# A change to a kernel

A Trainium2 kernel in raw Bass. Each change is traced through the code before it is run; then its result is given, and at the end why.

## The inputs

From the reference program:

~~~python
kernel_name = 'mk_gps_d1_gnn_r64_01d85c'
~~~

The reference program's inputs, by name, type and shape:

~~~text
x: float32 [50000, 256]
src: int32 [12500]
dst: int32 [12500]
edge_attr_64: float32 [12500, 64]
edge_weight: float32 [12500]
node_type_100: int32 [50000]
L0_gnn_embed_table: float32 [100, 256]
L0_gnn_W_dist: float32 [64, 256]
L0_gnn_b_dist: float32 [256]
L0_gnn_W_comb: float32 [512, 256]
L0_gnn_b_comb: float32 [256]
L0_mix_t: float32 [4]
L0_mix_w_qkv: float32 [256, 384]
L0_mix_mem_kv: float32 [2, 4, 32, 4]
L0_mix_w_out: float32 [128, 256]
L0_mix_b_out: float32 [256]
L0_mix_g_out: float32 [256]
L0_mix_g_pre: float32 [256]
L0_ffn_attention_mask: float32 [8, 1, 1, 64]
L0_ffn_wr: float32 [256, 1]
L0_ffn_br: float32 [1]
L0_ffn_w1: float32 [256, 1024]
L0_ffn_b1: float32 [1024]
L0_ffn_w2: float32 [1024, 256]
L0_ffn_b2: float32 [256]
~~~

## The kernel

This version passes the check below. Parts that the changes do not touch are left out, as marked.

~~~python
from contextlib import ExitStack
import numpy as np
import concourse.bass as bass
from concourse import mybir
F32 = mybir.dt.float32
BF16 = mybir.dt.bfloat16
F16 = mybir.dt.float16
I32 = mybir.dt.int32
ALU = mybir.AluOpType
ACT = mybir.ActivationFunctionType
AX = mybir.AxisListType
P = 128
J = 4
BLOCK = P * J
LN_EPS = 1e-5
# ... lines 16 to 19 left out
class Step:
# ... lines 21 to 26 left out
    def of(self, scale, per):
        here = self.base // per * scale
        return here if self.i is None else self.i * (4 // per * scale) + here
# ... lines 30 to 32 left out
    def ring(self, k):
        return self.base % k
    def within(self, count):
        return self.i is not None or 0 <= self.base < count
# ... lines 37 to 46 left out
def graph_layer(nc, a, out):
    x_d = a["x"]
    N, C = x_d.shape
    E = a["src"].shape[0]
    RBF = a["edge_attr_64"].shape[1]
    HID = a["L0_mix_w_out"].shape[0]
    HEADS = a["L0_mix_mem_kv"].shape[1]
    DH = HID // HEADS
    MEM = a["L0_mix_mem_kv"].shape[3]
    SPECIES = a["L0_gnn_embed_table"].shape[0]
    FF = a["L0_ffn_w1"].shape[1]
    NB = -(-N // BLOCK)
    COLS = NB * J
    TAIL = (N - (NB - 1) * BLOCK) // J
    NT = -(-E // P)
# ... lines 62 to 68 left out
    FK = FF // P
# ... lines 70 to 72 left out
    with ctx:
        def sb(name, shape, dt=F32):
            return ctx.enter_context(nc.sbuf_tensor(name, shape, dt))
        def sem(name):
            return ctx.enter_context(nc.semaphore(name))
# ... lines 78 to 80 left out
        bias_tmp = sb("bias_tmp", [P, 3, C], BF16)
        before = sb("before", [P, P])
# ... lines 83 to 89 left out
        wk_s = sb("wk_s", [P, 2, 2, P], BF16)
        wq_s = sb("wq_s", [P, 2, 2, P], BF16)
        wc_s = sb("wc_s", [P, 2, 2, C], BF16)
        w1_s = sb("w1_s", [P, 2, 2, FF], BF16)
        w2_s = sb("w2_s", [P, 2, FK, C], BF16)
# ... lines 95 to 98 left out
        bias_b = sb("bias_b", [P, 3, C], BF16)
# ... lines 100 to 111 left out
        stat2 = sb("stat2", [P, COLS, 4])
# ... lines 113 to 116 left out
        area = sb("area", [P, AREA])
# ... lines 118 to 131 left out
        la = Layout()
# ... lines 133 to 148 left out
        attr = la(NT, RBF)
        ends = la(2, NT, dt=I32)
        dst_f = la(NT)
        dst_p = la(NT)
        dst_c = la(NT)
# ... lines 154 to 161 stand in the diff
        rank = la(COLS)
        rk = la(3, NB)
        slot_i = la(COLS, dt=I32)
# ... lines 165 to 178 left out
        st_qkv = la(2, 3 * P)
        st_comb = la(2, C)
        g_pre = la(2)
# ... lines 182 to 189 stand in the diff
        ctx_t = la(P)
        lb = Layout()
        lb(4, J, C)
        xn = lb(2, J, C)
        s_b = lb(4, J, C)
        ag = lb(2, J, C)
        xs_b = lb(2, 2, 2, BLOCK, dt=BF16)
        q_e = lb(2, BLOCK)
        q_t = lb(2, BLOCK)
        q_max = lb(2, 16)
        q_sum = lb(2, 16)
        q_inv = lb(2, 16)
        sq_junk = lb(J, C)
        dot_junk = lb(J, C)
        sumsq = lb(4, J)
# ... lines 205 to 211 stand in the diff
        idx_b = lb(4, J, dt=I32)
        lt = Layout()
        w_all = lt(COLS)
        t_cmp = lt(COLS)
        t_cmp3 = lt(3, COLS)
        t_gt = lt(COLS)
        t_eq = lt(COLS)
        t_sel = lt(COLS)
# ... lines 220 to 225 left out
        t_fi = lt(NB, dt=I32)
        j_pat = lt(COLS)
        hot5 = lt(COLS, 3, REL, dt=BF16)
        hot_l = lt(2, J, P, dt=BF16)
        part = lt(REL, NB)
        part2 = lt(REL, NB)
        blk512 = lt(NB)
        part_t = lt(REL, P)
# ... lines 234 to 239 stand in the diff
        g_r = lc(4, J, C)
        par = lc(4, J, 4)
        ln_c = lc(2, J, C)
        xs_c = lc(2, 2, 2, BLOCK, dt=BF16)
        h_f = lc(4, BLOCK)
        h_s = lc(2, 2, FK, BLOCK, dt=BF16)
# ... lines 246 to 250 left out
        constants_ready = sem("constants_ready")
        pool_init = sem("pool_init")
        dve_init = sem("dve_init")
        weights_in = sem("weights_in")
# ... lines 255 to 264 stand in the diff
        hot_ready = sem("hot_ready")
        hot_used = sem("hot_used")
        counted = sem("counted")
# ... lines 268 to 322 left out
        q_exp = sem("q_exp")
        q_sums = sem("q_sums")
        q_scaled = sem("q_scaled")
        qt_ps = sem("qt_ps")
        qt_ready = sem("qt_ready")
        mix_ready = sem("mix_ready")
        sumsq_ready = sem("sumsq_ready")
# ... lines 330 to 335 stand in the diff
        ln_step = sem("ln_step")
        o_ready = sem("o_ready")
# ... lines 338 to 363 left out
        y_half = sem("y_half")
        y_ps = sem("y_ps")
# ... lines 366 to 383 stand in the diff
            n = rows_of(s)
            rows = s.n * BLOCK
            return t[bass.ds(rows, n * J), :].rearrange("(p j) c -> p j c", j=J)
        LOOP_A = (4, 4 + (NB - 6 - 4) // 4 * 4)
# ... lines 388 to 394 stand in the diff
            def load(dst, src, spread=False):
                sp.dma_start(dst, src, allow_slow_non_contiguous=spread).then_inc(weights_in, 16)
            sp.wait_ge(pool_init, 5)
            n_full = FULL_LANES * NT
            for k, name in enumerate(("dst", "src")):
                sp.dma_start(ends[0:FULL_LANES, k], a[name][0:n_full].rearrange("(p t) -> p t", t=NT)).then_inc(edges_in, 16)
                sp.dma_start(ends[FULL_LANES:FULL_LANES + 1, k, 0:LAST_LANE], a[name][n_full:E].rearrange("(p t) -> p t", p=1)).then_inc(edges_in, 16)
            sp.dma_start(cut[0:FULL_LANES, :], a["edge_weight"][0:n_full].rearrange("(p t) -> p t", t=NT)).then_inc(edges_in, 16)
            sp.dma_start(cut[FULL_LANES:FULL_LANES + 1, 0:LAST_LANE], a["edge_weight"][n_full:E].rearrange("(p t) -> p t", p=1)).then_inc(edges_in, 16)
# ... lines 404 to 410 left out
            for k, name in enumerate(("L0_gnn_b_comb", "L0_mix_b_out", "L0_ffn_b2")):
                load(st_bias[:, k, :], a[name].rearrange("(o n) -> o n", o=1).to_broadcast([P, C]))
            load(gout_r[:], a["L0_mix_g_out"].rearrange("(o n) -> o n", o=1).to_broadcast([P, C]))
            load(wr_r[:], a["L0_ffn_wr"].rearrange("n o -> o n").to_broadcast([P, C]))
            load(br_c[:], a["L0_ffn_br"].rearrange("(o n) -> o n", o=1).to_broadcast([P, 1]))
            load(b1_c[:], a["L0_ffn_b1"].rearrange("(m p) -> p m", p=P), spread=True)
            load(mem_k[:], a["L0_mix_mem_kv"][0].rearrange("h d m -> (h d) m"))
            load(mem_v[:], a["L0_mix_mem_kv"][1].rearrange("h d m -> (h d) m"))
            part112 = FULL_LANES // 16 * 16
# ... lines 420 to 427 stand in the diff
            def load_a(s):
                if s.within(NB):
                    wait(sp, normed, (s - 3).n)
                    sp.dma_start(x_r[0:rows_of(s), s.ring(4)], x_block(x_d, s)).then_inc(x_in[s.ring(4)], 16)
            run_steps(sp, 0, NB - 1, *LOOP_A, load_a)
            sp.wait_ge(stage_a_done, 1)
            def traffic_b(s):
                ld, st = s + 3, s - 6
                if ld.within(NB):
                    wait(sp, u_ready, (ld - 3).n)
                    sp.dma_start(x_r[0:rows_of(ld), ld.ring(4)], x_block(x_d, ld)).then_inc(xb_in[ld.ring(4)], 16)
                if st.within(NB):
                    wait(sp, o_ready, (st + 1).n)
# ... lines 441 to 446 stand in the diff
            g = nc.gpsimd
            g.iota(ends[:, 0], pattern=[[0, NT]], base=N, channel_multiplier=0).then_inc(pool_init, 1)
            g.memset(cut, 0.0).then_inc(pool_init, 1)
            g.iota(ends[:, 1], pattern=[[0, NT]], base=0, channel_multiplier=0).then_inc(pool_init, 1)
# ... lines 451 to 458 left out
            g.memset(ones[:], 1.0).then_inc(constants_ready, 1)
            pool.wait_ge(constants_ready, 1)
# ... lines 461 to 463 left out
            g.affine_select(out=same_head[:].rearrange("p (h d) -> p h d", d=DH), in_=ones[:].rearrange("p (h d) -> p h d", d=DH),
                            compare_op=ALU.is_ge, fill=0.0, base=0, pattern=[[-DH, HEADS], [0, DH]], channel_multiplier=1).then_inc(constants_ready, 1)
# ... lines 466 to 492 stand in the diff
            pool.wait_ge(slots_stored, 16)
            pool.wait_ge(table_zeroed, 16)
            def step_a(s):
                nxt = s + 2
                if nxt.ring(2) == 0 and nxt.within(NB):
                    k = nxt.ring(4) // 2
                    wait(pool, pow_in_ready, nxt.of(1, 2) + 1)
                    g.tensor_tensor(pow_out[:, k], pow_in[:, k], half_neg[:].rearrange("p (a b) -> p a b", a=2), ALU.pow).then_inc(pow_ready, 1)
                t = s + 2
                if t.within(NT):
                    k = t.ring(4)
                    wait(pool, ends_ready, t.n + 1)
                    wait(pool, emb_in[k], t.of(16, 4))
                    wait(pool, lead_step, (t - 3).of(4, 1))
                    g.indirect_dma_start(kind_c[:, k:k + 1], None, a["node_type_100"].rearrange("(n o) -> n o", o=1),
                                         bass.IndirectOffsetOnAxis(ap=end_c[:, k, 1:2], axis=0), bounds_check=N - 1, oob_is_err=False).then_inc(kinds_in[k], 16)
                    g.indirect_dma_start(slot_c[:, k:k + 1], None, slot_tab,
                                         bass.IndirectOffsetOnAxis(ap=end_c[:, k, 0:1], axis=0), bounds_check=NB * BLOCK - 1, oob_is_err=False).then_inc(slots_in[k], 16)
                t = s + 1
                if t.within(NT):
                    k = t.ring(4)
                    wait(pool, kinds_in[k], t.of(16, 4) + 16)
                    wait(pool, msg_ready, (t - 3).n)
                    g.indirect_dma_start(emb[:, k], None, a["L0_gnn_embed_table"],
                                         bass.IndirectOffsetOnAxis(ap=kind_c[:, k:k + 1], axis=0), bounds_check=SPECIES - 1, oob_is_err=False).then_inc(emb_in[k], 16)
                t = s - 2
                if t.within(NT):
                    wait(pool, contrib_ready, t.n + 1)
                    wait(pool, added, t.of(16, 1))
# ... lines 522 to 524 left out
            pool.wait_ge(added, 16 * NT)
            pool.wait_ge(stage_a_done, 1)
            def step_b(s):
                t = s + 1
                if t.within(NB):
# ... lines 530 to 534 left out
                    for j in range(J):
                        g.indirect_dma_start(ag[:, k, j], None, agg_tab, bass.IndirectOffsetOnAxis(ap=idx_b[:, t.ring(4), j:j + 1], axis=0),
                                             bounds_check=TABLE - 1, oob_is_err=False).then_inc(ag_in[k], 16)
                if s.within(NB):
                    n, k = rows_of(s), s.ring(2)
# ... lines 540 to 558 stand in the diff
            def step_c(s):
                t = s + 2
                if t.within(NC):
                    k = t.ring(4)
                    wait(pool, cols_c, t.n + 1)
                    wait(pool, scattered[k], t.of(16 * J, 4))
                    for j in range(J):
                        g.indirect_dma_start(g_r[:, k, j], None, out, bass.IndirectOffsetOnAxis(ap=row_c[:, k, j:j + 1], axis=0),
# ... lines 567 to 579 left out
        @block.scalar
        def _(act):
            sc = nc.scalar
# ... lines 583 to 597 stand in the diff
                    n = rows_of(b)
                    wait(act, et_ready, b.n + 1)
                    wait(act, sums_ready, (b - 1).n)
                    sc.copy(e_n[0:n, b.ring(2)], psum[3][0:n, :]).then_inc(en_ready, 1)
                if s.within(NB):
                    n = rows_of(s)
# ... lines 604 to 610 left out
                if t.within(NT):
                    wait(act, attr_tr, t.n + 1)
                    wait(act, filter_ready, (t - 1).n)
                    sc.copy(attr_t[0:RBF, t.ring(2)], psum[5][0:RBF, 0:P]).then_inc(attr_t_ready, 1)
                b = s + 1
                if b.within(NB):
                    n, k4, h = rows_of(b), b.ring(4), b.ring(2) * J
                    pr = pair[:, k4 // 2]
                    wait(act, scale_step, b.of(5, 2) + 5)
                    wait(act, x_in[k4], b.of(16, 4) + 16)
# ... lines 621 to 625 left out
                if t.within(NT):
                    wait(act, merged, t.n + 1)
                    sc.copy(msg_t[:, t.ring(2)], psum[6][:, 0:C]).then_inc(merged_t, 1)
                b = s - 1
                if b.within(NB):
# ... lines 631 to 636 left out
                    sc.activation(decay[:, k:k + 1], run_max[:, (k - 1) % 4:(k - 1) % 4 + 1], ACT.Exp, bias=neg_max[:, k:k + 1]).then_inc(exp_ready, 1)
                t = s - 1
                if t.within(NT):
                    wait(act, contrib_ps, t.n + 1)
                    wait(act, added, (t - 1).of(16, 1))
                    sc.copy(contrib[:, t.ring(2)], psum[6][:, C:2 * C]).then_inc(contrib_ready, 1)
            run_steps(act, -1, NB + 1, *LOOP_A, step_a)
            act.wait_ge(g_step, 2)
            sc.activation(mem_e, mem_k[:], ACT.Exp, bias=neg_max[:, (NB - 1) % 4:(NB - 1) % 4 + 1], accum_out=small[:, 8:9]).then_inc(g_act, 1)
            def step_b(s):
                b = s - 3
                if b.within(NB):
# ... lines 649 to 651 left out
                    sc.copy(q_t[:, b.ring(2)].rearrange("p (j r) -> p j r", j=J)[:, :, 0:n], psum[3][:].rearrange("p (j r) -> p j r", j=J)[:, :, 0:n]).then_inc(qt_ready, 1)
# ... lines 653 to 661 left out
                if b.within(NB):
                    n, k = rows_of(b), b.ring(2)
                    wait(act, xb_in[b.ring(4)], b.of(16, 4) + 16)
# ... lines 665 to 670 left out
                if b.within(NB):
                    n, k = rows_of(b), b.ring(2)
                    wait(act, qmax_step, 2 * b.n + 2)
                    for j in range(J):
                        col = b.n * J + j
                        ins = sc.activation(q_e[0:n, k, j * P:(j + 1) * P], q_e[0:n, k, j * P:(j + 1) * P], ACT.Exp,
                                            scale=inv_rms[0:n, bass.ds(col, 1)])
                    ins.then_inc(q_exp, 1)
                b = s - 3
                if b.within(NB):
                    n = rows_of(b)
                    wait(act, mix_ready, b.n + 1)
                    for j in range(J):
                        ins = sc.activation(sq_junk[0:n, j], psum[6 + j // 2][0:n, j % 2 * C:(j % 2 + 1) * C], ACT.Square,
                                            accum_out=sumsq[0:n, b.ring(4), j:j + 1])
                    ins.then_inc(sumsq_ready, 1)
                b = s - 6
                if b.within(NB):
                    n, k = rows_of(b), b.ring(2)
                    wait(act, factors_ready, b.n + 1)
                    wait(act, o_stored[k], b.of(16, 2))
# ... lines 692 to 698 stand in the diff
                        wait(act, h_ps, s.of(FK, 1) + m + 1)
                        wait(act, h_lo, s.of(FK, 1) + m - 3)
                        sc.activation(h_f[:, m % 4], psum[2 + m % 4][:], ACT.Gelu_apprx_tanh, bias=b1_c[:, m:m + 1]).then_inc(h_act, 1)
                b = s + 1
                if b.within(NC):
                    wait(act, ct_ready, b.n + 1)
                    wait(act, h_ps, (b - 1).of(FK, 1))
# ... lines 706 to 710 left out
        def _(dve):
            v = nc.vector
            def split(parts, whole, done=None):
                v.tensor_copy(parts[0], whole).then_inc(dve_init, 1)
                split.count += 1
                dve.wait_ge(dve_init, split.count)
# ... lines 717 to 719 left out
            def chain(ins):
                ins.then_inc(dve_init, 1)
                split.count += 1
                dve.wait_ge(dve_init, split.count)
            def ranks(mask, rank_out, tmp, turn):
# ... lines 725 to 728 left out
                v.tensor_tensor_scan(tmp[:, 1], ones[:, 0:1].to_broadcast([P, NB]), psum[5][:, 0:NB], 0.0, ALU.mult, ALU.add).then_inc(rank_step, 1)
                dve.wait_ge(rank_step, 6 * turn - 5)
                v.tensor_tensor(tmp[:, 2], tmp[:, 1], psum[5][:, 0:NB], ALU.subtract).then_inc(rank_step, 1)
# ... lines 732 to 748 left out
            dve.wait_ge(constants_ready, 3)
# ... lines 750 to 756 left out
            chain(v.tensor_scalar(ei[:, 2], ends[:, 0], 3, None, ALU.bitwise_and))
            chain(v.tensor_tensor(ei[:, 1], ei[:, 1], ei[:, 2], ALU.bitwise_or))
            v.tensor_copy(dst_f, ends[:, 0])
# ... lines 760 to 774 stand in the diff
            chain(v.tensor_scalar(count, rank, FAR, None, ALU.subtract))
            chain(v.tensor_tensor(count, count, touched, ALU.mult))
            v.tensor_scalar(agg_row[:], count, FAR, None, ALU.add)
            v.tensor_copy(slot_i, rank).then_inc(slots_ready, 1)
            dve.wait_ge(weights_in, 16 * N_WEIGHTS)
# ... lines 780 to 785 left out
            def step_a(s):
# ... lines 787 to 800 left out
                if t.within(NT):
# ... lines 802 to 805 left out
                    v.tensor_scalar(diag[:, k], ident[:], dst_f[:, bass.ds(t.n, 1)], None, ALU.mult).then_inc(edge_cols, 1)
# ... lines 807 to 811 left out
                if t.within(NT):
                    wait(dve, kinds_in[t.ring(4)], t.of(16, 4))
                    wait(dve, slots_in[t.ring(4)], t.of(16, 4))
                    v.tensor_copy(end_c[:, t.ring(4)], ends[:, :, bass.ds(t.n, 1)].rearrange("p a o -> p (a o)")).then_inc(ends_ready, 1)
# ... lines 816 to 820 left out
                if first:
                    k, at, cols = b.ring(4) // 2, b.of(5, 2), bass.ds(b.n * J, 2 * J)
                    pr = pair[:, k]
                    wait(dve, pow_ready, b.of(1, 2) + 1)
# ... lines 825 to 829 left out
                    wait(dve, scale_step, at + 3)
                    v.tensor_tensor(pr[:, 9], pr[:, 8], pow_out[:, k, 1], ALU.mult).then_inc(scale_step, 1)
                    v.tensor_copy(shift[:, cols], pr[:, 8]).then_inc(scale_step, 1)
                q = s + 2
                stats = q.ring(2) == 0 and q.within(NB)
                if stats:
                    kq, at = q.ring(4) // 2, q.of(5, 2)
                    pq = pair[:, kq]
                    for h in range(2):
                        b = q + h
                        n = rows_of(b)
                        wait(dve, x_in[b.ring(4)], b.of(16, 4) + 16)
# ... lines 842 to 853 left out
                if stats:
                    wait(dve, stats_step, at + 1)
# ... lines 856 to 861 left out
                if edges:
                    wait(dve, dst_row, t.n + 1)
                    wait(dve, merged, (t - 1).n)
                    v.tensor_scalar(equal[:, k], psum[7][:, 0:P], dst_f[:, bass.ds(t.n, 1)], None, ALU.is_equal).then_inc(equal_ready, 1)
                if stats:
                    wait(dve, stats_step, at + 2)
                    v.scalar_tensor_tensor(pq[:, 3], pq[:, 1], 0.25, pq[:, 1], ALU.mult, ALU.mult).then_inc(stats_step, 1)
                if edges:
                    wait(dve, slots_in[k4], t.of(16, 4) + 16)
                    v.tensor_tensor(lead[:, k, 1:2], spare_row[:], slot_c[:, k4:k4 + 1], ALU.subtract).then_inc(lead_step, 1)
                    wait(dve, equal_ready, t.n + 1)
                    v.tensor_tensor_reduce(junk_p, equal[:, k], earlier[:], 1.0, 0.0, ALU.mult, ALU.add, lead[:, k, 0:1]).then_inc(lead_step, 1)
                if stats:
                    wait(dve, stats_step, at + 3)
# ... lines 876 to 879 left out
                if stats:
                    wait(dve, stats_step, at + 4)
                    v.tensor_scalar(pow_in[:, kq, 0], pq[:, 4], LN_EPS, None, ALU.add).then_inc(stats_step, 1)
                if edges:
                    wait(dve, lead_step, 4 * t.n + 3)
                    wait(dve, added, (t - 3).of(16, 1))
                    v.scalar_tensor_tensor(goal[:, k4:k4 + 1], lead[:, k, 1:2], lead[:, k, 2:3], slot_c[:, k4:k4 + 1], ALU.mult, ALU.add).then_inc(lead_step, 1)
                if stats:
                    wait(dve, stats_step, at + 5)
                    v.reciprocal(pq[:, 5], pow_in[:, kq, 0]).then_inc(scale_step, 1)
                if edges:
                    wait(dve, filter_ready, t.n + 1)
                    wait(dve, emb_in[k4], t.of(16, 4) + 16)
                    v.scalar_tensor_tensor(msg[:, k], psum[5][:, 0:C], cut2[:, bass.ds(t.n, 1)], emb[:, k4], ALU.mult, ALU.mult).then_inc(msg_ready, 1)
                if stats:
                    wait(dve, scale_step, at + 1)
                    v.tensor_tensor(pq[:, 6], pq[:, 5], pq[:, 4], ALU.mult).then_inc(scale_step, 1)
                if stats:
                    wait(dve, scale_step, at + 2)
# ... lines 899 to 914 left out
            v.tensor_scalar(small[:, 4:5], small[:, 3:4], float(DH) ** -0.5, None, ALU.mult).then_inc(g_step, 1)
# ... lines 916 to 920 left out
            dve.wait_ge(added, 16 * NT)
            v.tensor_copy(small[:, 5:6], small[:, 4:5]).then_inc(stage_a_done, 1)
            def step_b(s):
                b = s + 2
                if b.within(NB):
                    k = b.ring(4)
                    wait(dve, s_ready, (b - 3).n)
                    v.tensor_copy(idx_b[:, k], agg_row[:, bass.ds(b.n * J, J)]).then_inc(idx_ready, 1)
# ... lines 929 to 938 left out
                if b.within(NB):
                    n = rows_of(b)
                    wait(dve, powb_ready, b.n + 1)
                    wait(dve, o_ready, (b - 3).n)
                    for j in range(J):
                        ins = v.scalar_tensor_tensor(x1[0:n, b.ring(4), j], psum[6 + j // 2][0:n, j % 2 * C:(j % 2 + 1) * C], powb_out[0:n, (b + 1).ring(2), 0, j:j + 1],
                                                     gout_r[0:n], ALU.mult, ALU.mult)
                    ins.then_inc(mix_used, 1)
# ... lines 947 to 956 stand in the diff
                    wait(dve, xbt_ready, s.n + 1)
                    wait(dve, bhi_ready, s.n + 1)
                    def part(t):
                        return t.rearrange("p (j r) -> p j r", j=J)[:, :, 0:n]
                    for k in range(2):
                        ins = v.tensor_tensor(part(xs_b[:, s.ring(2), 1, k]), part(psum[k][:]), part(xs_b[:, s.ring(2), 0, k]), ALU.subtract)
                    ins.then_inc(blo_ready, 1)
                b = s - 1
                if b.within(NB):
                    n, k = rows_of(b), b.ring(2)
                    wait(dve, q_ready, b.n + 1)
                    q4 = psum[2][0:n, :].rearrange("p (h d) -> p h d", d=DH)
                    v.tensor_reduce(q_max[0:n, k], q4, AX.X, ALU.max).then_inc(qmax_step, 1)
                    wait(dve, qmax_step, 2 * b.n + 1)
                    wait(dve, qt_ps, (b - 1).n)
                    v.tensor_tensor(q_e[0:n, k].rearrange("p (h d) -> p h d", d=DH), q4, q_max[0:n, k].unsqueeze(2).to_broadcast([n, 16, DH]), ALU.subtract).then_inc(qmax_step, 1)
# ... lines 973 to 982 stand in the diff
                    wait(dve, q_exp, b.n + 1)
                    v.tensor_reduce(q_sum[0:n, k], q_e[0:n, k].rearrange("p (h d) -> p h d", d=DH), AX.X, ALU.add).then_inc(q_sums, 1)
                    wait(dve, q_sums, 2 * b.n + 1)
# ... lines 986 to 1020 stand in the diff
            for k in range(2):
                dve.wait_ge(o_stored[k], 16 * (NB // 2))
            mean, r = stat2[:, :, 0], stat2[:, :, 1]
            chain(v.tensor_scalar(t_cmp, mean, wr_sum[:, 0:1], None, ALU.mult))
            chain(v.tensor_tensor(t_cmp, dot2[:], t_cmp, ALU.subtract))
            chain(v.tensor_tensor(t_cmp, t_cmp, r, ALU.mult))
            chain(v.tensor_scalar(stat2[:, :, 2], t_cmp, br_c[:, 0:1], None, ALU.add))
# ... lines 1028 to 1033 left out
            v.tensor_copy(stat2[:, :, 1], t_rank).then_inc(params_ready, 1)
# ... lines 1035 to 1038 left out
            v.tensor_scalar(t_cmp, w_all, 0.0, None, ALU.is_ge, ALU.add, accum_out=cnt).then_inc(t_counts, 1)
# ... lines 1040 to 1048 left out
            v.tensor_scalar(t_cmp, w_all, fl.bitcast(F32), None, ALU.is_lt, ALU.add, accum_out=cnt).then_inc(t_counts, 1)
# ... lines 1050 to 1056 left out
            with dve.Fori(0, 15) as i:
                v.tensor_tensor(cand3, unit3, key.to_broadcast([P, 3]), ALU.bitwise_or).then_inc(t_step, 1)
                wait(dve, t_step, i * 5 + 1)
                v.tensor_tensor(fl3, cand3, mask.to_broadcast([P, 3]), ALU.bitwise_xor).then_inc(t_step, 1)
# ... lines 1061 to 1074 left out
            v.tensor_scalar(t_gt, w_all, fl.bitcast(F32), None, ALU.is_gt, ALU.add, accum_out=cnt).then_inc(t_counts, 1)
# ... lines 1076 to 1130 left out
                chain(v.tensor_scalar(place[0:NB, k], iota_c[0:NB, 0:LISTED], small[0:NB, 24 + k:25 + k], None, ALU.is_equal))
            v.tensor_copy(small[:, 21:22], small[:, 20:21]).then_inc(part_in, 1)
            chain(v.tensor_scalar(pad_far, iota_c[:, 0:LISTED], float(P), lane_id[:, 0:1], ALU.mult, ALU.add))
# ... lines 1134 to 1139 stand in the diff
                b = s + 1
                if s.within(NC):
                    k = s.ring(2)
                    wait(dve, y_ps, (s - 1).of(2, 1))
                    for m in range(FK):
                        wait(dve, h_act, s.of(FK, 1) + m + 1)
                        v.tensor_copy(h_s[:, k, 0, m], h_f[:, m % 4]).then_inc(h_hi, 1)
                        wait(dve, h_hi, s.of(FK, 1) + m + 1)
                        v.tensor_tensor(h_s[:, k, 1, m], h_f[:, m % 4], h_s[:, k, 0, m], ALU.subtract).then_inc(h_lo, 1)
# ... lines 1149 to 1167 left out
            def columns_c(b):
                k = b.ring(4)
                wait(dve, scattered[k], b.of(16 * J, 4))
                v.tensor_copy(row_c[:, k], list_keep[:, bass.ds(b.n * J, J)]).then_inc(cols_c, 1)
            def normalise_c(b):
                k4, k = b.ring(4), b.ring(2)
                wait(dve, rows_in[k4], b.of(16 * J, 4) + 16 * J)
                wait(dve, pars_in[k4], b.of(16 * J, 4) + 16 * J)
# ... lines 1176 to 1179 left out
            def finish_c(b, h):
                k4 = b.ring(4)
                wait(dve, y_ps, b.of(2, 1) + h + 1)
                for j in (2 * h, 2 * h + 1):
                    row = g_r[:, k4, j]
# ... lines 1185 to 1188 left out
        def _(pe):
# ... lines 1190 to 1203 left out
            pe.wait_ge(constants_ready, 3)
            def count_tile(k, ready, first, last):
# ... lines 1206 to 1219 stand in the diff
                if b.within(NB):
                    n = rows_of(b)
                    wait(pe, exp_ready, b.n + 1)
# ... lines 1223 to 1293 left out
            def step_b(s):
# ... lines 1295 to 1303 left out
                if b.within(NB):
# ... lines 1305 to 1307 left out
                    wait(pe, qmax_step, b.of(2, 1))
# ... lines 1309 to 1312 left out
                if b.within(NB):
                    n = rows_of(b)
                    wait(pe, qt_ready, b.n + 1)
                    wait(pe, mix_used, b.n)
# ... lines 1317 to 1331 left out
                if b.within(NB):
                    n = rows_of(b)
                    wait(pe, q_scaled, b.n + 1)
# ... lines 1335 to 1363 left out
            t_.transpose(psum[7][0:NB, P:2 * P], t_first, ident[:]).then_inc(part_tr, 1)
            pe.wait_ge(part_in, 1)
# ... lines 1366 to 1371 stand in the diff
                    wait(pe, chi_ready, s.n + 1)
                    wait(pe, clo_ready, s.n + 1)
                    for m in range(FK):
                        wait(pe, h_act, s.of(FK, 1) + m - 3)
                        three(psum[2 + m % 4][:], lambda x, k: w1_s[:, x, k, m * P:(m + 1) * P], lambda y, k: xs_c[:, kk, y, k]).then_inc(h_ps, 1)
# ... lines 1377 to 1385 left out
                if b.within(NC):
                    kk = b.ring(2)
                    wait(pe, h_lo, b.of(FK, 1) + FK)
# ... lines 1389 to 1413 left out
~~~

## The check

Each version is built for the chip and then run in the instruction-level simulator with its race detector on. The run must end, and the outputs must be finite and agree with the reference within bounds. A version can fail by a data race, a semaphore race, a deadlock, NaN or inf, wrong values, a read of memory that it has not written, or a refusal by the build. The simulator fills memory that was never written with NaN and refuses most reads of bytes that still belong to an earlier tile.

## Change 1, to the kernel above

~~~diff
--- before.py
+++ after.py
@@ -154,8 +154,8 @@
         ei = la(3, NT, dt=I32)
         cut = la(NT)
         cut2 = la(NT)
-        hot_p = la(2, P, dt=BF16)
-        hot_c = la(2, COLS, dt=BF16)
+        hot_p = la(4, P, dt=BF16)
+        hot_c = la(4, COLS, dt=BF16)
         zero = la(C)
         count = la(COLS)
         touched = la(COLS)
@@ -182,8 +182,6 @@
         st_bias = la(3, C)
         sp_bias = la(2, 3, C)
         top_a = la.at
-        st_w1 = la(2, FF)
-        st_w2 = la(FK, C)
         acc_t = la(2, P)
         mem_e = la(MEM)
         mem_t = la(2, P)
@@ -205,7 +203,8 @@
         mix_r = lb(4, 4, J)
         x1 = lb(4, J, C)
         o_b = lb(2, J, C)
-        bn_b = lb(J, 6)
+        var_junk = lb(J, C)
+        varsum = lb(4, J)
         ln_b = lb(2, 8, J)
         powb_in = lb(2, 2, J)
         powb_out = lb(2, 2, J)
@@ -234,6 +233,8 @@
         first_c = lt(1)
         place = lt(REL, LISTED)
         pad_far = lt(LISTED)
+        st_w1 = lt(2, FF)
+        st_w2 = lt(FK, C)
         lc = Layout()
         listed = lc(LISTED, dt=I32)
         row_c = lc(4, J, dt=I32)
@@ -255,10 +256,14 @@
         edges_in = sem("edges_in")
         table_zeroed = sem("table_zeroed")
         weights_ready = sem("weights_ready")
+        ffn_in = sem("ffn_in")
+        ffn_upper = sem("ffn_upper")
+        ffn_ready = sem("ffn_ready")
+        bias_act = sem("bias_act")
+        bias_pool = sem("bias_pool")
         qkv_scaled = sem("qkv_scaled")
         comb_plus = sem("comb_plus")
         halves_ready = sem("halves_ready")
-        pool_step = sem("pool_step")
         edge_prep = sem("edge_prep")
         angle_ready = sem("angle_ready")
         cos_ready = sem("cos_ready")
@@ -330,6 +335,8 @@
         powb_in_ready = sem("powb_in_ready")
         powb_ready = sem("powb_ready")
         factors_ready = sem("factors_ready")
+        mean_ready = sem("mean_ready")
+        var_ready = sem("var_ready")
         mix_used = sem("mix_used")
         u_ready = sem("u_ready")
         x1_ready = sem("x1_ready")
@@ -366,18 +373,19 @@
         y_ready = sem("y_ready")
         scattered = [sem(f"scattered{k}") for k in range(4)]
         pool_count = nc.gpsimd.alloc_register("pool_count")
-        def wait(eng, s, value):
+        dve_count = nc.vector.alloc_register("dve_count")
+        def wait(eng, s, value, apart=False):
             if isinstance(value, int):
                 if value > 0:
                     eng.wait_ge(s, value)
+            elif apart or eng is nc.gpsimd:
+                count = pool_count if eng is nc.gpsimd else dve_count
+                eng.reg_mov(count, value)
+                eng.wait_ge(constants_ready, 1)
+                eng.wait_ge(s, count)
             else:
-                if eng is nc.gpsimd:
-                    eng.reg_mov(pool_count, value)
-                    eng.wait_ge(constants_ready, 1)
-                    eng.wait_ge(s, pool_count)
-                else:
-                    eng.wait_ge(s, value)
-                    eng.wait_ge(constants_ready, 1)
+                eng.wait_ge(s, value)
+                eng.wait_ge(constants_ready, 1)
         def rows_of(s, count=NB):
             return TAIL if s.is_last(count) else P
         def x_block(t, s):
@@ -388,7 +396,7 @@
         LOOP_B = (8, 8 + (NB - 4 - 8) // 4 * 4)
         LAST_B = NB + 5
         LOOP_C = (4, 4 + (NC - 3 - 4) // 4 * 4)
-        N_WEIGHTS = 21
+        N_WEIGHTS = 19
         block = ctx.enter_context(nc.Block())
         @block.sync
         def _(sp):
@@ -420,8 +428,6 @@
             load(attr[0:part112], a["edge_attr_64"][0:part112 * NT, :].rearrange("(p t) c -> p t c", t=NT))
             load(attr[part112:FULL_LANES], a["edge_attr_64"][part112 * NT:n_full, :].rearrange("(p t) c -> p t c", t=NT))
             load(attr[FULL_LANES:FULL_LANES + 1, 0:LAST_LANE], a["edge_attr_64"][n_full:E, :].rearrange("(p t) c -> p t c", p=1))
-            load(st_w1, a["L0_ffn_w1"].rearrange("(k p) n -> p k n", p=P))
-            load(st_w2, a["L0_ffn_w2"].rearrange("(k p) n -> p k n", p=P))
             sp.dma_start(agg_tab.rearrange("(p r) c -> p r c", p=P), zero.unsqueeze(1).to_broadcast([P, TABLE // P, C])).then_inc(table_zeroed, 16)
             sp.wait_ge(slots_ready, 1)
             sp.dma_start(slot_tab.rearrange("(b p j) o -> p b (j o)", p=P, j=J), slot_i.rearrange("p (b j) -> p b j", j=J)).then_inc(slots_stored, 16)
@@ -441,6 +447,8 @@
                     sp.dma_start(x_block(out, st), o_b[0:rows_of(st), st.ring(2)]).then_inc(o_stored[st.ring(2)], 16)
             run_steps(sp, -3, LAST_B, *LOOP_B, traffic_b)
             sp.wait_ge(params_ready, 1)
+            sp.dma_start(st_w1, a["L0_ffn_w1"].rearrange("(k p) n -> p k n", p=P)).then_inc(ffn_in, 16)
+            sp.dma_start(st_w2, a["L0_ffn_w2"].rearrange("(k p) n -> p k n", p=P)).then_inc(ffn_in, 16)
             sp.dma_start(row_tab.rearrange("(b p j) k -> p b (j k)", p=P, j=J), stat2[:].rearrange("p (b j) k -> p b (j k)", j=J)).then_inc(params_stored, 16)
         @block.gpsimd
         def _(pool):
@@ -466,27 +474,17 @@
             pool.wait_ge(constants_ready, 2)
             g.affine_select(out=same_head[:].rearrange("p (h d) -> p h d", d=DH), in_=same_head[:].rearrange("p (h d) -> p h d", d=DH),
                             compare_op=ALU.is_ge, fill=0.0, base=DH - 1, pattern=[[DH, HEADS], [0, DH]], channel_multiplier=-1).then_inc(constants_ready, 1)
-            def chain(ins):
-                ins.then_inc(pool_step, 1)
-                chain.count += 1
-                pool.wait_ge(pool_step, chain.count)
-            chain.count = 0
             pool.wait_ge(weights_in, 16 * N_WEIGHTS)
             for k in range(2):
                 ins = g.tensor_tensor(st_comb[:, k, k * P:(k + 1) * P], st_comb[:, k, k * P:(k + 1) * P], ident[:], ALU.add)
             ins.then_inc(comb_plus, 1)
             pool.wait_ge(comb_plus, 1)
-            chain(g.memset(bias_b[96:128], 0.0))
-            chain(g.tensor_scalar(st_bias, st_bias, 1.0 / 32, None, ALU.mult))
-            chain(g.tensor_copy(bias_b[0:32], st_bias[0:32]))
-            chain(g.tensor_copy(bias_tmp[:], st_bias))
-            chain(g.tensor_tensor(sp_bias[:, 0], st_bias, bias_tmp[:], ALU.subtract))
-            chain(g.tensor_copy(bias_b[32:64], sp_bias[32:64, 0]))
-            chain(g.tensor_copy(bias_tmp[:], sp_bias[:, 0]))
-            chain(g.tensor_tensor(sp_bias[:, 1], sp_bias[:, 0], bias_tmp[:], ALU.subtract))
-            chain(g.tensor_copy(bias_b[64:96], sp_bias[64:96, 1]))
+            for k in range(2):
+                pool.wait_ge(bias_act, 2 * k + 2)
+                g.tensor_tensor(sp_bias[:, k], sp_bias[:, 0] if k else st_bias, bias_tmp[:], ALU.subtract).then_inc(bias_pool, 1)
+                pool.wait_ge(bias_pool, k + 1)
             pool.wait_ge(halves_ready, 1)
-            for parts, whole in ((wq_s, st_qkv[:, :, 0:P]), (wk_s, st_qkv[:, :, P:2 * P]), (wc_s, st_comb), (w1_s, st_w1), (w2_s, st_w2)):
+            for parts, whole in ((wq_s, st_qkv[:, :, 0:P]), (wk_s, st_qkv[:, :, P:2 * P]), (wc_s, st_comb)):
                 ins = g.tensor_tensor(parts[:, 1], whole, parts[:, 0], ALU.subtract)
             ins.then_inc(weights_ready, 1)
             pool.wait_ge(weights_ready, 1)
@@ -540,19 +538,15 @@
                     wait(pool, xn_ready, s.n + 1)
                     wait(pool, ag_in[k], s.of(16 * J, 2) + 16 * J)
                     g.tensor_tensor(x_r[0:n, s.ring(4)], x_r[0:n, s.ring(4)], ag[0:n, k], ALU.add).then_inc(s_ready, 1)
-                t = s - 1
-                if t.within(NB):
-                    n, k = rows_of(t), t.ring(2)
-                    wait(pool, q_sums, 2 * t.n + 2)
-                    wait(pool, q_exp, t.n + 1)
-                    v = q_e[0:n, k].rearrange("p (h d) -> p h d", d=DH)
-                    g.tensor_tensor(v, v, q_inv[0:n, k].unsqueeze(2).to_broadcast([n, 16, DH]), ALU.mult).then_inc(q_scaled, 1)
                 t = s - 3
                 if t.within(NB + 2):
                     k = (t + 1).ring(2)
                     wait(pool, powb_in_ready, t.n + 1)
                     g.tensor_tensor(powb_out[:, k], powb_in[:, k], half_neg[:, 0:2 * J].rearrange("p (a b) -> p a b", a=2), ALU.pow).then_inc(powb_ready, 1)
             run_steps(pool, -1, LAST_B, *LOOP_B, step_b)
+            pool.wait_ge(ffn_upper, 1)
+            g.tensor_tensor(w1_s[:, 1], st_w1, w1_s[:, 0], ALU.subtract)
+            g.tensor_tensor(w2_s[:, 1], st_w2, w2_s[:, 0], ALU.subtract).then_inc(ffn_ready, 1)
             pool.wait_ge(params_stored, 16)
             for k in range(2):
                 pool.wait_ge(o_stored[k], 16 * (NB // 2))
@@ -583,15 +577,25 @@
             act.wait_ge(angle_ready, 1)
             sc.activation(cut2, cut2, ACT.Sin).then_inc(cos_ready, 1)
             act.wait_ge(weights_in, 16 * N_WEIGHTS)
+            sc.activation(st_bias, st_bias, ACT.Copy, scale=1.0 / 32).then_inc(bias_act, 1)
+            act.wait_ge(bias_act, 1)
+            sc.copy(bias_b[0:32], st_bias[0:32])
+            sc.copy(bias_tmp[:], st_bias).then_inc(bias_act, 1)
+            act.wait_ge(bias_pool, 1)
+            sc.copy(bias_b[32:64], sp_bias[32:64, 0])
+            sc.activation(bias_b[96:128], st_bias[96:128], ACT.Copy, scale=0.0).then_inc(bias_act, 1)
+            sc.copy(bias_tmp[:], sp_bias[:, 0]).then_inc(bias_act, 1)
             for k in range(2):
                 ins = sc.activation(st_qkv[:, k], st_qkv[:, k], ACT.Copy, scale=g_pre[:, k:k + 1])
             ins.then_inc(qkv_scaled, 1)
             act.wait_ge(qkv_scaled, 1)
             act.wait_ge(comb_plus, 1)
             sc.copy(wv_f[:], st_qkv[:, :, 2 * P:3 * P])
-            for parts, whole in ((wq_s, st_qkv[:, :, 0:P]), (wk_s, st_qkv[:, :, P:2 * P]), (wc_s, st_comb), (w1_s, st_w1), (w2_s, st_w2)):
+            for parts, whole in ((wq_s, st_qkv[:, :, 0:P]), (wk_s, st_qkv[:, :, P:2 * P]), (wc_s, st_comb)):
                 ins = sc.copy(parts[:, 0], whole)
             ins.then_inc(halves_ready, 1)
+            act.wait_ge(bias_pool, 2)
+            sc.copy(bias_b[64:96], sp_bias[64:96, 1]).then_inc(bias_act, 1)
             def step_a(s):
                 b = s - 2
                 if b.within(NB):
@@ -692,7 +696,18 @@
                     for j in range(J):
                         ins = sc.activation(o_b[0:n, k, j], x1[0:n, b.ring(4), j], ACT.Identity, scale=mix_r[0:n, b.ring(4), 2, j:j + 1], bias=mix_r[0:n, b.ring(4), 3, j:j + 1])
                     ins.then_inc(o_ready, 1)
+                b = s - 4
+                if b.within(NB):
+                    n = rows_of(b)
+                    wait(act, mean_ready, b.n + 1)
+                    for j in range(J):
+                        ins = sc.activation(var_junk[0:n, j], x1[0:n, b.ring(4), j], ACT.Square, bias=ln_b[0:n, b.ring(2), 0, j:j + 1],
+                                            accum_out=varsum[0:n, b.ring(4), j:j + 1])
+                    ins.then_inc(var_ready, 1)
             run_steps(act, -1, LAST_B, *LOOP_B, step_b)
+            act.wait_ge(ffn_in, 32)
+            sc.copy(w1_s[:, 0], st_w1)
+            sc.copy(w2_s[:, 0], st_w2).then_inc(ffn_upper, 1)
             def step_c(s):
                 if s.within(NC):
                     for m in range(FK):
@@ -760,15 +775,15 @@
             v.tensor_copy(dst_p, ei[:, 0])
             chain(v.tensor_copy(dst_c, ei[:, 1]))
             def hot(t, k, used):
-                if used is not None:
-                    wait(dve, hot_used, used)
+                wait(dve, hot_used, used)
                 v.tensor_scalar(hot_p[:, k], iota_h[:, 0:P], dst_p[:, bass.ds(t, 1)], None, ALU.is_equal)
                 v.tensor_scalar(hot_c[:, k], iota_h[:, 0:COLS], dst_c[:, bass.ds(t, 1)], None, ALU.is_equal).then_inc(hot_ready, 1)
-            hot(0, 0, None)
-            hot(1, 1, None)
-            with dve.Fori(0, NT // 2 - 1) as i:
-                for k in range(2):
-                    hot(i * 2 + (2 + k), k, i * 2 + (1 + k))
+            PEEL_E = 4 + NT % 4
+            for t in range(PEEL_E):
+                hot(t, t % 4, t - 3)
+            with dve.Fori(0, (NT - PEEL_E) // 4) as i:
+                for k in range(4):
+                    hot(i * 4 + (PEEL_E + k), (PEEL_E + k) % 4, i * 4 + (PEEL_E + k - 3))
             dve.wait_ge(counted, 1)
             chain(v.tensor_scalar(touched, psum[7][:, 0:COLS], 0.5, None, ALU.is_gt))
             ranks(touched, rank, rk, 1)
@@ -947,10 +962,10 @@
                 b = s - 6
                 if b.within(NB):
                     cols = bass.ds(b.n * J, J)
-                    mr, means, rr = mix_r[:, b.ring(4)], ln_b[:, b.ring(2), 0], powb_out[:, (b + 1).ring(2), 1]
+                    mr, less, rr = mix_r[:, b.ring(4)], ln_b[:, b.ring(2), 0], powb_out[:, (b + 1).ring(2), 1]
                     wait(dve, powb_ready, b.n + 3)
                     v.tensor_scalar(mr[:, 2], rr, 1.0, None, ALU.add)
-                    v.scalar_tensor_tensor(mr[:, 3], means, -0.5, rr, ALU.mult, ALU.mult).then_inc(factors_ready, 1)
+                    v.tensor_tensor(mr[:, 3], less, rr, ALU.mult).then_inc(factors_ready, 1)
                     v.tensor_copy(stat2[:, cols, 1], rr)
                 if s.within(NB):
                     n = rows_of(s)
@@ -973,10 +988,14 @@
                 b = s - 4
                 if b.within(NB):
                     n = rows_of(b)
-                    wait(dve, mix_used, b.n + 1)
-                    v.tensor_tensor(x1[0:n, b.ring(4)], x1[0:n, b.ring(4)], s_b[0:n, b.ring(4)], ALU.add).then_inc(x1_ready, 1)
+                    wait(dve, mix_used, b.n + 1, apart=True)
+                    for j in range(J):
+                        row = x1[0:n, b.ring(4), j]
+                        ins = v.tensor_tensor_reduce(row, row, s_b[0:n, b.ring(4), j], 1.0, 0.0, ALU.add, ALU.add, ln_b[0:n, b.ring(2), 1, j:j + 1])
+                    ins.then_inc(x1_ready, 1)
                     wait(dve, x1_ready, b.n + 1)
-                    moments(b, (0,))
+                    v.tensor_scalar(ln_b[:, b.ring(2), 0], ln_b[:, b.ring(2), 1], -1.0 / C, None, ALU.mult).then_inc(mean_ready, 1)
+                    weigh(b, (0,))
                 b = s - 1
                 if b.within(NB):
                     n, k = rows_of(b), b.ring(2)
@@ -986,35 +1005,37 @@
                     v.reciprocal(q_inv[0:n, k], q_sum[0:n, k]).then_inc(q_sums, 1)
                 b = s - 4
                 if b.within(NB):
-                    moments(b, (1,))
+                    weigh(b, (1,))
+                b = s - 1
+                if b.within(NB):
+                    n, k = rows_of(b), b.ring(2)
+                    wait(dve, q_sums, 2 * b.n + 2)
+                    qv = q_e[0:n, k].rearrange("p (h d) -> p h d", d=DH)
+                    v.tensor_tensor(qv, qv, q_inv[0:n, k].unsqueeze(2).to_broadcast([n, 16, DH]), ALU.mult).then_inc(q_scaled, 1)
                 b = s - 3
                 if b.within(NB + 2):
                     if b.within(NB):
                         wait(dve, sumsq_ready, b.n + 1)
+                    if (b - 2).within(NB):
+                        wait(dve, var_ready, (b - 2).n + 1)
+                    v.tensor_scalar(powb_in[:, s.ring(2), 1], varsum[:, (b - 2).ring(4)], 1.0 / C, LN_EPS, ALU.mult, ALU.add)
                     v.tensor_scalar(powb_in[:, s.ring(2), 0], sumsq[:, b.ring(4)], 1.0 / C, RMS_FLOOR ** 2 / C, ALU.mult, ALU.max).then_inc(powb_in_ready, 1)
                 b = s - 4
                 if b.within(NB):
-                    lb_, cols, at = ln_b[:, b.ring(2)], bass.ds(b.n * J, J), b.of(4, 1)
-                    moments(b, (2, 3)).then_inc(ln_step, 1)
-                    wait(dve, ln_step, at + 1)
-                    v.tensor_tensor(lb_[:, 0], bn_b[:, :, 1], bn_b[:, :, 4], ALU.add)
-                    v.tensor_tensor(lb_[:, 1], bn_b[:, :, 1], bn_b[:, :, 4], ALU.subtract)
-                    v.tensor_tensor(lb_[:, 2], bn_b[:, :, 2], bn_b[:, :, 5], ALU.add).then_inc(ln_step, 1)
+                    lb_, cols = ln_b[:, b.ring(2)], bass.ds(b.n * J, J)
+                    weigh(b, (2, 3)).then_inc(ln_step, 1)
+                    wait(dve, ln_step, b.n + 1)
+                    v.tensor_scalar(stat2[:, cols, 0], lb_[:, 0], -1.0, None, ALU.mult)
                     v.tensor_copy(dot2[:, cols], lb_[:, 6])
-                    wait(dve, ln_step, at + 2)
-                    v.scalar_tensor_tensor(lb_[:, 3], lb_[:, 1], 0.25, lb_[:, 1], ALU.mult, ALU.mult)
-                    v.tensor_scalar(lb_[:, 4], lb_[:, 2], 1.0 / C, LN_EPS, ALU.mult, ALU.add).then_inc(ln_step, 1)
-                    v.tensor_scalar(stat2[:, cols, 0], lb_[:, 0], 0.5, None, ALU.mult)
-                    wait(dve, ln_step, at + 3)
-                    v.tensor_tensor(powb_in[:, (s + 1).ring(2), 1], lb_[:, 4], lb_[:, 3], ALU.add).then_inc(ln_step, 1)
-            def moments(b, js):
+            def weigh(b, js):
                 n = rows_of(b)
                 for j in js:
-                    v.bn_stats(bn_b[0:n, j], x1[0:n, b.ring(4), j])
                     ins = v.tensor_tensor_reduce(dot_junk[0:n, j], x1[0:n, b.ring(4), j], wr_r[0:n], 1.0, 0.0, ALU.mult, ALU.add, ln_b[0:n, b.ring(2), 6, j:j + 1])
                 return ins
-            v.memset(bn_b, 0.0)
+            v.memset(varsum, 1.0)
             v.memset(ln_b, 0.0)
+            v.memset(powb_in, 1.0)
+            v.memset(sumsq, 1.0)
             chain(v.memset(mix_r, 1.0))
             run_steps(dve, -2, LAST_B, *LOOP_B, step_b)
             dve.wait_ge(factors_ready, NB)
@@ -1134,6 +1155,7 @@
             chain(v.tensor_scalar(pad_far, pad_far, K_SEL - 0.5, FAR, ALU.is_gt, ALU.mult))
             dve.wait_ge(list_ps, 1)
             chain(v.tensor_tensor(list_keep[:], psum[5][:, 0:LISTED], pad_far, ALU.add))
+            dve.wait_ge(ffn_ready, 1)
             chain(v.memset(g_r, 0.0))
             chain(v.memset(par, 0.0))
             def step_c(s):
@@ -1206,14 +1228,16 @@
                 wait(pe, hot_ready, ready)
                 ins = mm(psum[7][:, 0:COLS], hot_p[:, k], hot_c[:, k], first, last)
                 ins.then_inc(counted if last else hot_used, 1)
-            count_tile(0, 1, True, False)
-            count_tile(1, 2, False, False)
-            with pe.Fori(0, NT // 2 - 2) as i:
-                for k in range(2):
-                    count_tile(k, i * 2 + (3 + k), False, False)
-            count_tile(0, NT - 1, False, False)
-            count_tile(1, NT, False, True)
+            PEEL_E = 4 + NT % 4
+            for t in range(PEEL_E):
+                count_tile(t % 4, t + 1, t == 0, False)
+            with pe.Fori(0, (NT - PEEL_E) // 4 - 1) as i:
+                for k in range(4):
+                    count_tile((PEEL_E + k) % 4, i * 4 + (PEEL_E + k + 1), False, False)
+            for t in range(NT - 4, NT):
+                count_tile(t % 4, t + 1, False, t == NT - 1)
             rank_totals(rk[:, 0], 1)
+            pe.wait_ge(bias_act, 5)
             pe.wait_ge(weights_ready, 1)
             def step_a(s):
                 b = s - 2
@@ -1366,6 +1390,7 @@
             for k in range(REL):
                 ins = mm(psum[5][:, 0:LISTED], part_t[0:NB, k], place[0:NB, k], k == 0, k == REL - 1)
             ins.then_inc(list_ps, 1)
+            pe.wait_ge(ffn_ready, 1)
             def step_c(s):
                 if s.within(NC):
                     kk = s.ring(2)
~~~

### Trace

1. Inventory, in diff order.
   - `hot_p`, `hot_c` grow from 2 slots to 4.
   - `st_w1`, `st_w2` move from layout `la` to `lt`.
   - `bn_b` goes; `var_junk`, `varsum` come in `lb`.
   - Semaphores `ffn_in`, `ffn_upper`, `ffn_ready`, `bias_act`, `bias_pool`, `mean_ready`, `var_ready` are added and `pool_step` is removed.
   - `wait` gains `apart` with a Vector register.
   - `N_WEIGHTS` goes 21 to 19 and two loads move after `params_ready`.
   - Bias splitting is shared by ScalarE and GpSimd.
   - The `q_scaled` multiply moves from GpSimd to VectorE.
   - Variance moves to a ScalarE `Square`; the row sum comes from `tensor_tensor_reduce`.
   - The hot loops on VectorE and PE step by 4; PE waits `bias_act` 5 and `ffn_ready`; VectorE waits `ffn_ready` before `memset(g_r)`.

2. Hot ring, VectorE. `hot(t, t % 4, t - 3)`: t=0..3 waits on at most 0, which `if value > 0` drops. For t=4 the wait is `hot_used` 1, so tile 0 has been read from slot 0. Inside the loop, `i * 4 + (PEEL_E + k - 3)` is again t-3, and the slot `(PEEL_E + k) % 4` is t%4. NT-PEEL_E is a multiple of 4. The last t=NT-1 needs NT-4, and PE gives NT-1 increments.

3. Hot ring, PE. The peel covers 0..PEEL_E-1, the loop covers up to NT-5, and the tail `range(NT - 4, NT)` covers the rest. Each waits `hot_ready` t+1. `first` is true only at t=0 and `last` only at NT-1, so bank 7 gets one accumulation group. Counts agree on both sides.

4. Bias chain. ScalarE scales `st_bias` (`bias_act` 1), waits on it, writes `bias_b[0:32]` and `bias_tmp` (2). GpSimd waits 2, writes `sp_bias[:, 0]` (`bias_pool` 1). ScalarE waits 1, writes rows 32:64, zeroes rows 96:128 (3), rewrites `bias_tmp` (4). Is the old `bias_tmp` still being read? `bias_pool` 1 completes that read. GpSimd waits 4, writes `sp_bias[:, 1]` (2). ScalarE waits 2 and writes rows 64:96 (5), and `pe.wait_ge(bias_act, 5)` closes the reader. Zeroing by `scale=0.0` acts on loaded, finite data.

5. Can that chain lock? GpSimd bumps `comb_plus` before its first bias wait. ScalarE's wait for `comb_plus` comes after it has given `bias_act` 4. `halves_ready` is given before ScalarE waits `bias_pool` 2, and GpSimd gives that before waiting `halves_ready`. No cycle.

6. `N_WEIGHTS`: exactly two `load` calls go, so 19 matches the remaining increments.

7. FFN staging, write side. `st_w1` now overlays `lb`. The loads follow `sp.wait_ge(params_ready, 1)`. VectorE gives that after waiting for every `o_stored` and `factors_ready` NB. The last factors need `powb_ready` NB+2, hence GpSimd's last pow. ScalarE's last `var_junk` write precedes `var_ready`, which VectorE waited for. PE reads of `xs_b` and `q_t` precede the mix results. All printed `lb` users are finished.

8. FFN staging, read side. Two DMAs share `ffn_in`; `act.wait_ge(ffn_in, 32)` asks the full total, which respects the Trainium skill's DMA page (intermediate values prove nothing). ScalarE queues are strict FIFO, so `ffn_upper` on the second copy covers the first. GpSimd then writes both lower halves; each core goes in order, and `ffn_ready` on the second covers both. Its inputs came through `ffn_upper`.

9. Is staging overwritten early by `lc`? `g_r` and `par` memsets follow `dve.wait_ge(ffn_ready, 1)`. PE's `step_c` follows its own `ffn_ready` wait, and ScalarE's writes in its `step_c` wait for `h_ps` or `ct_ready`, which PE gives after that wait. Lock check: `ffn_ready` hangs on `params_ready` only, and GpSimd's next wait, `params_stored`, hung on that already. The sizes of `lt`, and other `lc` writers in omitted lines, cannot be checked.

10. `acc_t`, `mem_e`, `mem_t`, `ctx_t` move down in `la`. Could the new VectorE memsets of `varsum`, `powb_in`, `sumsq` hit them while in use? The memsets stand after `stage_a_done` in VectorE order; the last uses of those tiles are in omitted lines, so this stays a residual risk.

11. Row sum. `tensor_tensor_reduce(row, row, s_b..., 1.0, 0.0, ALU.add, ALU.add, ...)` has the argument form already used for `lead`, giving x1 + s_b and its sum. `x1_ready` b+1 is awaited before plane 1 of `ln_b` is read and before `weigh`. The result is -mean in plane 0, then `mean_ready`.

12. Plane 0 reuse (2 slots). Block b is written at step b+4 and block b+2 at step b+6. ScalarE's read of b ends with `var_ready` b+1, which VectorE awaits at step b+5, since `(b - 2)` is s-5. VectorE's own read in `mr[:, 3]` at step b+6 stands earlier in the step than the new write. Ordered, because VectorE awaits `x1_ready` between that read and the new write.

13. `varsum` (4 slots). At s=3 and 4 the slots read are 2 and 3, filled by `memset(varsum, 1.0)`. At s=5 block 0 is read after `var_ready` 1. At s=NB+4, block NB-1 after `var_ready` NB. ScalarE overwrites block s-5's slot only for block s-1, after `mean_ready` s from VectorE step s+3.

14. `powb_in` pairing. At step s plane 1 holds block s-5 in slot s%2; GpSimd pow t=s-3 reads slot (t+1)%2, the same parity. Factors for b wait `powb_ready` b+3, pow t=b+2, output slot (b+3)%2, which is `(b + 1).ring(2)`. Overwriting at step s needs pow t=s-5 done; the step waits `powb_ready` s-3 where b=s-6 is in range.

15. Does ScalarE's new wait lock? At the end of step s it waits for `mean_ready` of block s-4, given in VectorE step s before that step's waits on `q_exp` and `sumsq_ready`. ScalarE's `factors_ready` wait is met by VectorE early in step s. No printed back edge.

16. `q_scaled`. VectorE waits `q_sums` 2b+2, multiplies `q_e` in place, and increments once per block; PE waits b+1. Reuse of the slot at b+2 waits `qt_ps` b+1. Its only added predecessor is `weigh(b, (1,))`, which has no wait.

17. Algebra. `less` is -mean, so -mean*rr equals the old -0.5*(sum of half means)*rr. `stat2` plane 0 gets the mean. Variance is the squared deviation over C plus `LN_EPS`. `ln_step` now rises once per block and is awaited at b+1. `apart` copies the register route GpSimd uses and picks `dve_count`.

18. Weighing. No printed line yields a fault. The riskiest new access is the late load into `st_w1` over `lb`, closed by `sp.wait_ge(params_ready, 1)` on entry and `dve.wait_ge(ffn_ready, 1)` on exit. Residual doubt lies in omitted layout sizes and the stage A tail. The forecast is a pass.

Verdict before the run: it passes the check (chance of passing: 79 in 100).

### Result

The version failed with a data race.

~~~text
RaceCondition: Single-core race (core 0)
WRITE(area) without proper synchronization with prior op WRITE(area) which is Activation instruction #3426, but this WRITE is only synchronized with Activation instructions through #3421.
Prior Instruction I-3151 : ACT Activation wait:S[mean_ready]>=97 out=[dt.float32@area_set+24752:[[35000, 128], [1, 256]], dt.float32@area_set+25776:[[35000, 128], [1, 1]]] in=[dt.float32@area_set+18608:[[35000, 128], [1, 256]], dt.float32@area_set+25792:[[35000, 128], [1, 1]], 1, 0] func=ActivationFunctionType.Square 
Current Instruction I-3162 : ACT Activation wait:S[mean_ready]>=98 out=[dt.float32@area_set+24752:[[35000, 84], [1, 256]], dt.float32@area_set+25780:[[35000, 84], [1, 1]]] in=[dt.float32@area_set+19632:[[35000, 84], [1, 256]], dt.float32@area_set+25824:[[35000, 84], [1, 1]], 1, 0] func=ActivationFunctionType.Square 
~~~

## Trying a fix

The message names two ScalarE Square writes at area offset 24752, `var_junk[0:n, 0]`: the prior, for `mean_ready` 97, is block 96; the current, for 98, is block 97. `var_junk` has one slot. VectorE gives `mean_ready` 98 in step 101 before its wait for `var_ready` 97, so that count does not cover block 96. ScalarE's `factors_ready` wait for block 95 reaches back through `powb_ready` 98 only to `var_ready` 96, matching #3421; four `o_b` activations then precede #3426. Earlier steps are likely covered by `mix_ready` of block s-3, absent at step 101. The added Square loop set this off. With one slot, a repair must complete the previous block's writes before reuse. Waiting on ScalarE's own `var_ready` supplies this at every step, without a larger layout. The other printed junk tiles are covered.

~~~diff
--- before.py
+++ after.py
@@ -701,4 +701,5 @@
                     n = rows_of(b)
                     wait(act, mean_ready, b.n + 1)
+                    wait(act, var_ready, b.n)
                     for j in range(J):
                         ins = sc.activation(var_junk[0:n, j], x1[0:n, b.ring(4), j], ACT.Square, bias=ln_b[0:n, b.ring(2), 0, j:j + 1],
~~~

Before block b, `var_ready` must equal at least b, so the last Square of block b-1 has completed. ScalarE has already issued every counted increment, and later ones follow this wait, so neither deadlock nor a semaphore race arises. Block 0 drops the zero wait. The patch adds no storage. The risks are one more dynamic wait value in ScalarE's loop, which may strain registers, and a later fault in the FFN staging that this race hid. Chance of passing: 83 in 100.

The patched version passed the check.

The run confirms that waiting on `var_ready` for the previous block before the `Square` loop removes the race; it was not run on a chip. The patch cures the reported fault: the Squares of a block now follow the completion of the previous block's Squares. One reading in the cause is wrong: `powb_ready` 98 also follows `wait(dve, sumsq_ready, b.n + 1)` for block 97, so #3421 is likely the last `sq_junk` Square of step 100, not a `var_junk` write.

## Why change 1 failed

The rule comes from the message: a second ScalarE write to the same bytes still needs a wait or an explicit drain that covers the first, even where the engine issues both in order. Before the change neither `var_junk` nor its `Square` loop existed, and the variance came from `bn_stats` on VectorE.

A chip would likely not be harmed (not run): nothing printed reads `var_junk`, the accumulators differ, and the Trainium skill's PSUM page calls ScalarE strict FIFO.

The trace in hindsight. No step followed `var_junk` from one block to the next. Step 1 listed it, step 7 treated it only as something finished before the FFN loads, and step 13 did the slot count for `varsum`, its neighbour with four slots. What orders the reuse of a scratch that one engine writes and nobody reads was not asked.

Step 12 already held the deciding fact: `var_ready` b+1 is awaited at VectorE step b+5. It remained to place `mean_ready` for block b+1 earlier in that same step, and to ask which other wait of ScalarE leads back. In earlier steps `mix_ready` for block s-3 likely does, through `qt_ready`, which ScalarE gives for that block in the same step; the PE lines that give `mix_ready` are left out. At step 101 block s-3 is 98, which is outside NB, so that wait is gone.

The printed `sq_junk` shows the contrast. It has one slot too, but its next block waits `mix_ready`; PE first waits `mix_used, b.n`, VectorE's `mix_used` waits `powb_ready`, and that follows `powb_in_ready` and `sumsq_ready`. Step 18's statement that no printed line yields a fault was therefore false, and its choice of the staging load as the riskiest access was misplaced: the patched version leaves that load as it was and passes.

To carry over. When a change adds a throwaway output that each block rewrites on one engine, trace whether some wait before the next write leads back to the previous write's completion, in the last steps too, where waits for later blocks drop out, and count slots from where that completion is awaited.
